# A change to a kernel

A Trainium2 kernel in Tile for eight cores. Each change is traced through the code before it is run; then its result is given, and at the end why.

## The inputs

From the reference program:

~~~python
kernel_name = 'mk_seq_postln_d1_jaxref_r4_5ff36b'
~~~

The reference program's inputs, by name, type and shape, before any split over the cores:

~~~text
L0_attn_x: bfloat16 [8, 512, 256]
L0_attn_W_disp: bfloat16 [256, 256]
L0_attn_W_val: bfloat16 [256, 256]
L0_attn_rel_pos_emb: bfloat16 [64, 16]
L0_attn_strain_fused_w: bfloat16 [32, 16]
L0_attn_strain_fused_b: bfloat16 [32]
L0_attn_pos_proj_w: bfloat16 [16, 16]
L0_attn_bond_out_w: bfloat16 [1, 16]
L0_attn_damage_out_w: bfloat16 [1, 16]
L0_attn_damage_out_b: bfloat16 [1]
L0_attn_c_proj_w: bfloat16 [256, 256]
L0_ffn_W1: bfloat16 [1024, 256]
L0_ffn_b1: bfloat16 [1024]
L0_ffn_W2: bfloat16 [256, 1024]
L0_ffn_b2: bfloat16 [256]
~~~

## The kernel

This version passes the check below.

~~~python
import concourse.bass as bass
from concourse import mybir
A = mybir.ActivationFunctionType
O = mybir.AluOpType
X = mybir.AxisListType.X
F32 = mybir.dt.float32
BF = mybir.dt.bfloat16
T = 512
PAD = 64
TP = T + PAD
DG = 16
CHUNKS = [(0, 256), (256, 256)]
EPS = 1e-5
def input_shard_spec():
    return {"L0_attn_x": (("core_a", "core_b", "hbm"), None, None)}
def view(ap, off, dims):
    return bass.AP(ap.tensor, ap.offset + off, [list(ap.ap[0])] + [list(d) for d in dims])
def kernel(tc, ins, outs):
    nc = tc.nc
    out = outs[0]
    x_d = ins["L0_attn_x"]
    with (
        tc.sbuf_pool(name="const", bufs=1) as cp,
        tc.sbuf_pool(name="work", bufs=2) as wp,
        tc.psum_pool(name="pu", bufs=2) as pu,
        tc.psum_pool(name="pl", bufs=1) as pl,
        tc.psum_pool(name="pm", bufs=2) as pm,
    ):
        xn = cp.tile([128, 4, 256], BF, name="xn")
        xr = x_d[0].rearrange("(a p) c -> p a c", p=128)
        nc.sync.dma_start(out=xn[:, 0:2, :], in_=xr[:, 0:2, :])
        wd = cp.tile([128, 2, 256], BF, name="wd")
        nc.scalar.dma_start(out=wd[:], in_=ins["L0_attn_W_disp"].rearrange("(g p) c -> p g c", p=128))
        wf = cp.tile([32, 16], BF, name="wf")
        nc.gpsimd.dma_start(out=wf[:], in_=ins["L0_attn_strain_fused_w"][:, :])
        nc.sync.dma_start(out=xn[:, 2:4, :], in_=xr[:, 2:4, :])
        rel = cp.tile([64, 16], BF, name="rel")
        nc.sync.dma_start(out=rel[:], in_=ins["L0_attn_rel_pos_emb"][:, :])
        pw = cp.tile([16, 16], BF, name="pw")
        nc.sync.dma_start(out=pw[:], in_=ins["L0_attn_pos_proj_w"][:, :])
        vec = cp.tile([128, 5], BF, name="vec")
        sb = ins["L0_attn_strain_fused_b"][:]
        for j, (t, o) in enumerate(
            [(sb, 0), (sb, 16), (ins["L0_attn_bond_out_w"][0], 0), (ins["L0_attn_damage_out_w"][0], 0)]
        ):
            nc.gpsimd.dma_start(out=vec[:, j : j + 1], in_=bass.AP(t.tensor, t.offset + o, [[0, 8], [1, 16], [1, 1]]))
        t = ins["L0_attn_damage_out_b"][:]
        nc.gpsimd.dma_start(out=vec[:, 4:5], in_=bass.AP(t.tensor, t.offset, [[0, 128], [1, 1]]))
        wv = cp.tile([128, 2, 256], BF, name="wv")
        nc.sync.dma_start(out=wv[:], in_=ins["L0_attn_W_val"].rearrange("(g p) c -> p g c", p=128))
        cw = cp.tile([128, 2, 256], BF, name="cw")
        nc.sync.dma_start(out=cw[:], in_=ins["L0_attn_c_proj_w"].rearrange("(g p) c -> p g c", p=128))
        w1 = cp.tile([128, 8, 256], BF, name="w1")
        nc.sync.dma_start(out=w1[:], in_=ins["L0_ffn_W1"].rearrange("(a p) c -> p a c", p=128))
        w2 = cp.tile([128, 2, 1024], BF, name="w2")
        nc.sync.dma_start(out=w2[:], in_=ins["L0_ffn_W2"].rearrange("(a p) f -> p a f", p=128))
        b1n = cp.tile([8, 128], BF, name="b1n")
        nc.sync.dma_start(out=b1n[:], in_=ins["L0_ffn_b1"].rearrange("(a p) -> a p", p=128))
        b2r = cp.tile([1, 256], BF, name="b2r")
        nc.sync.dma_start(out=b2r[:], in_=ins["L0_ffn_b2"].rearrange("(a c) -> a c", a=1))
        ident = cp.tile([128, 128], BF, name="ident")
        nc.vector.memset(ident[:], 1.0)
        nc.gpsimd.affine_select(ident[:], ident[:], [[-1, 128]], O.is_equal, 0.0, base=0, channel_multiplier=1)
        nident = cp.tile([128, 128], BF, name="nident")
        nc.vector.tensor_scalar(nident[:], ident[:], -1.0, None, O.mult)
        hm = cp.tile([128, 8], BF, name="hm")
        nc.vector.memset(hm[:], 1.0)
        nc.gpsimd.affine_select(hm[:], hm[:], [[-16, 8]], O.is_ge, 0.0, base=0, channel_multiplier=1)
        nc.gpsimd.affine_select(hm[:], hm[:], [[16, 8]], O.is_ge, 0.0, base=15, channel_multiplier=-1)
        xT = cp.tile([128, 2, TP], BF, name="xT")
        nc.vector.memset(xT[:, :, 0:PAD], 0.0)
        Pb = cp.tile([128, 2, TP], BF, name="Pb")
        Pd = cp.tile([128, 2, TP], BF, name="Pd")
        nc.vector.memset(Pb[:, :, 0:PAD], 0.0)
        nc.vector.memset(Pd[:, :, 0:PAD], 0.0)
        def misc(shape, dt, name):
            return pm.tile(shape, dt, name=name, tag="misc")
        wfr = cp.tile([32, 8, 16], BF, name="wfr")
        nc.vector.tensor_copy(wfr[:], view(wf[:], 0, [[0, 8], [1, 16]]))
        pf = misc([128, 32], F32, "pf")
        nc.tensor.matmul(pf[:], wfr[:].rearrange("p a b -> p (a b)"), ident[0:32, 0:32], start=True, stop=True)
        bd = cp.tile([128, 2, 8, 16], BF, name="bd")
        for ty in range(2):
            nc.vector.tensor_tensor(
                bd[:, ty], view(pf[:], ty * 16, [[0, 8], [1, 16]]), view(hm[:], 0, [[1, 8], [0, 16]]), O.mult
            )
        WcT = cp.tile([128, 2, 2, 256], BF, name="WcT")
        for ct in range(2):
            ps = misc([128, 2, 256], F32, "psw")
            for g in range(2):
                nc.tensor.matmul(
                    ps[:, g], wd[:, g, ct * 128 : (ct + 1) * 128], bd[:].rearrange("p a b c -> p (a b c)"),
                    start=True, stop=True,
                )
            nc.scalar.copy(WcT[:, ct], ps[:])
        def x_tokens(a0):
            for ct in range(2):
                ps = misc([128, 256], BF, "psx")
                for a in range(2):
                    nc.tensor.transpose(ps[:, a * 128 : (a + 1) * 128], xn[:, a0 + a, ct * 128 : (ct + 1) * 128], ident[:])
                nc.vector.tensor_copy(xT[:, ct, PAD + a0 * 128 : PAD + a0 * 128 + 256], ps[:])
            c0 = PAD + a0 * 128
            for ty, dst in ((1, Pd), (0, Pb)):
                ps = misc([128, 2, 256], F32, "psp")
                for g in range(2):
                    for ct in range(2):
                        nc.tensor.matmul(
                            ps[:, g], WcT[:, ct, g, ty * 128 : (ty + 1) * 128], xT[:, ct, c0 : c0 + 256],
                            start=ct == 0, stop=ct == 1,
                        )
                (nc.vector.tensor_copy if ty == 0 else nc.scalar.copy)(dst[:, :, c0 : c0 + 256], ps[:])
        x_tokens(0)
        vecf = cp.tile([128, 5], F32, name="vecf")
        nc.vector.tensor_copy(vecf[:], vec[:])
        hbd = cp.tile([128, 1], F32, name="hbd")
        nc.vector.tensor_scalar(hbd[:], vecf[:, 4:5], 0.5, None, O.mult)
        ps = misc([16, 64], BF, "psr")
        nc.tensor.transpose(ps[:], rel[:], ident[0:64, 0:64])
        relT = cp.tile([16, 64], BF, name="relT")
        nc.vector.tensor_copy(relT[:], ps[:])
        idr = cp.tile([16, 8, 16], BF, name="idr")
        nc.vector.tensor_copy(idr[:], view(ident[0:16, :], 0, [[0, 8], [1, 16]]))
        ps = misc([16, 128], F32, "psr2")
        nc.tensor.matmul(ps[:], pw[:], idr[:].rearrange("p a b -> p (a b)"), start=True, stop=True)
        pwT = cp.tile([16, 128], BF, name="pwT")
        nc.vector.tensor_copy(pwT[:], ps[:])
        ps = misc([128, 64], F32, "psr3")
        nc.tensor.matmul(ps[:], pwT[:], relT[:], start=True, stop=True)
        pos = cp.tile([128, 64], F32, name="pos")
        nc.vector.tensor_scalar(pos[:], ps[:], vecf[:, 0:1], None, O.add)
        WO = cp.tile([128, 2, 4, 32], BF, name="WO")
        nc.vector.memset(WO[:], 0.0)
        for ty in range(2):
            nc.vector.tensor_scalar(
                view(WO[:], ty * 128, [[40, 4], [1, 8]]), view(hm[:], 0, [[0, 4], [1, 8]]),
                vecf[:, 2 + ty : 3 + ty], None, O.mult,
            )
        ones2 = cp.tile([128, 2, 32], BF, name="ones2")
        nc.vector.memset(ones2[:], 0.0)
        nc.vector.memset(ones2[:, 0, 0:16], 1.0)
        nc.vector.memset(ones2[:, 1, 16:32], 1.0)
        Gb = [cp.tile([128, DG, 2, 256], BF, name=f"Gb{i}") for i in range(2)]
        Gd = [cp.tile([128, DG, 2, 256], BF, name=f"Gd{i}") for i in range(2)]
        for i in range(2):
            nc.gpsimd.memset(Gb[i][:, :, :, 0:64], 0.0)
            nc.gpsimd.memset(Gd[i][:, :, :, 0:64], 0.0)
        Z = cp.tile([128, 32 * 96], BF, name="Z")
        nc.gpsimd.memset(Z[:], 0.0)
        VP = [cp.tile([96, 8, 8, 2, 32], BF, name=f"VP{i}") for i in range(2)]
        for v in VP:
            nc.gpsimd.memset(v[:], 0.0)
        mW = cp.tile([2, 2, 16], BF, name="mW")
        nc.gpsimd.memset(mW[:], 0.0)
        nc.gpsimd.affine_select(mW[:], mW[:], [[-1, 2], [0, 16]], O.not_equal, 1.0, base=0, channel_multiplier=1)
        mR = cp.tile([2, 64, 32], BF, name="mR")
        nc.gpsimd.memset(mR[:], 0.0)
        nc.gpsimd.affine_select(mR[:], mR[:], [[-1, 64], [1, 32]], O.is_ge, -1e30, base=0, channel_multiplier=32)
        def prep_val():
            wvT = cp.tile([128, 2, 256], BF, name="wvT")
            cwT = cp.tile([128, 2, 256], BF, name="cwT")
            for src, dst in ((wv, wvT), (cw, cwT)):
                for ct in range(2):
                    ps = misc([128, 256], BF, "pst")
                    for g in range(2):
                        nc.tensor.transpose(ps[:, g * 128 : (g + 1) * 128], src[:, g, ct * 128 : (ct + 1) * 128], ident[:])
                    nc.vector.tensor_copy(dst[:, ct], ps[:])
            return wvT, cwT
        def prep_ffn():
            b1T = cp.tile([128, 8], F32, name="b1T")
            ps = misc([128, 8], BF, "psb1")
            nc.tensor.transpose(ps[:], b1n[:], ident[0:8, 0:8])
            nc.vector.tensor_copy(b1T[:], ps[:])
            ab = cp.tile([128, 2], F32, name="ab")
            nc.vector.tensor_reduce(ab[:, 0:1], w1[:].rearrange("p a c -> p (a c)"), X, O.add, apply_absolute_value=True)
            nc.vector.tensor_reduce(ab[:, 1:2], w2[:].rearrange("p a c -> p (a c)"), X, O.add, apply_absolute_value=True)
            onf = cp.tile([128, 128], F32, name="onf")
            nc.vector.memset(onf[:], 1.0)
            ps = misc([128, 2], F32, "psab")
            nc.tensor.matmul(ps[:], onf[:], ab[:], start=True, stop=True)
            th = cp.tile([128, 2], F32, name="th")
            nc.vector.tensor_scalar(th[:], ps[:], 1.0 / (1024 * 256), 1e-8, O.mult, O.max)
            nc.vector.tensor_scalar(th[:], th[:], 0.5, None, O.mult)
            nth = cp.tile([128, 2], F32, name="nth")
            nc.vector.tensor_scalar(nth[:], th[:], -1.0, None, O.mult)
            W1T = cp.tile([128, 2, 1024], BF, name="W1T")
            W2T = cp.tile([128, 8, 256], BF, name="W2T")
            qa = cp.tile([128, 2048], BF, name="qa")
            qb = cp.tile([128, 2048], BF, name="qb")
            for j, w in ((0, w1), (1, w2)):
                wf_ = w[:].rearrange("p a c -> p (a c)")
                nc.gpsimd.tensor_scalar(qa[:], wf_, th[:, j : j + 1], None, O.is_gt)
                nc.gpsimd.tensor_scalar(qb[:], wf_, nth[:, j : j + 1], None, O.is_lt)
                nc.gpsimd.tensor_tensor(wf_, qa[:], qb[:], O.subtract)
            for ct in range(2):
                for f4 in range(2):
                    ps = misc([128, 512], BF, "pst")
                    for f in range(4):
                        nc.tensor.transpose(ps[:, f * 128 : (f + 1) * 128], w1[:, f4 * 4 + f, ct * 128 : (ct + 1) * 128], ident[:])
                    nc.vector.tensor_copy(W1T[:, ct, f4 * 512 : (f4 + 1) * 512], ps[:])
            for f2 in range(4):
                ps = misc([128, 2, 256], BF, "pst")
                for f in range(2):
                    for dt_ in range(2):
                        ft = f2 * 2 + f
                        nc.tensor.transpose(ps[:, f, dt_ * 128 : (dt_ + 1) * 128], w2[:, dt_, ft * 128 : (ft + 1) * 128], ident[:])
                nc.vector.tensor_copy(W2T[:, f2 * 2 : f2 * 2 + 2], ps[:])
            return b1T, W1T, W2T
        ones1 = cp.tile([1, 128], BF, name="ones1")
        nc.vector.memset(ones1[:], 1.0)
        epsn = cp.tile([128, 1], F32, name="epsn")
        nc.vector.memset(epsn[:], -0.5)
        def layernorm(ps, dst):
            st = wp.tile([128, 6], F32, name="st", bufs=4)
            nc.vector.bn_stats(st[:], ps)
            mv = wp.tile([128, 2], F32, name="mv", bufs=4)
            nc.vector.bn_aggr(mv[:], st[:])
            ve = wp.tile([128, 1], F32, name="ve", bufs=4)
            nc.vector.tensor_scalar(ve[:], mv[:, 1:2], EPS, None, O.add)
            rs = wp.tile([128, 1], F32, name="rs", bufs=4)
            nc.gpsimd.tensor_tensor(rs[:], ve[:], epsn[:], O.pow)
            nc.vector.tensor_scalar(dst, ps, mv[:, 0:1], rs[:], O.subtract, O.mult)
        every = cp.tile([128, 8, 4, 256], BF, name="every")
        def scores(ci, t0, n, prepared):
            w = n // 8
            L = wp.tile([128, 64, w], F32, name="L", bufs=1)
            for j in range(64 // DG):
                gb, gd = Gb[j % 2], Gd[j % 2]
                for u in range(DG // 4):
                    d0 = j * DG + 4 * u
                    lo = max(0, d0 - t0)
                    m = n - lo
                    c0 = PAD + t0 + lo
                    U = wp.tile([128, 4, 2, 256], BF, name="U", bufs=3)
                    nc.vector.tensor_tensor(
                        U[:, :, :, lo:n],
                        view(Pb[:], c0 - d0, [[-1, 4], [TP, 2], [1, m]]),
                        view(Pb[:], c0, [[0, 4], [TP, 2], [1, m]]),
                        O.subtract,
                    )
                    for k in range(4):
                        d = d0 + k
                        nc.vector.tensor_scalar(U[:, k, :, lo:n], U[:, k, :, lo:n], pos[:, 63 - d : 64 - d], None, O.add)
                    nc.scalar.activation(gb[:, 4 * u : 4 * u + 4, :, lo:n], U[:, :, :, lo:n], A.Gelu)
                    for v in range(2):
                        ps = pu.tile([128, 2, 2, 256], F32, name="psu")
                        for neg in range(2):
                            for k in range(2):
                                d = d0 + 2 * v + k
                                nc.tensor.matmul(
                                    ps[:, k, :, lo:n], (nident if neg else ident)[:],
                                    view(Pd[:], c0 - (0 if neg else d), [[TP, 2], [1, m]]),
                                    start=neg == 0, stop=neg == 1,
                                )
                        nc.scalar.activation(
                            gd[:, 4 * u + 2 * v : 4 * u + 2 * v + 2, :, lo:n], ps[:, :, :, lo:n], A.Gelu, bias=vecf[:, 1:2]
                        )
                lb = pl.tile([128, DG, w], F32, name="lb")
                ld = pl.tile([128, DG, w], F32, name="ld")
                first = [[True] * 4, [True] * 4]
                if t0 == 0:
                    nc.tensor.matmul(
                        lb[0:32], mW[:].rearrange("p a b -> p (a b)"), mR[:, j * DG : (j + 1) * DG, :],
                        start=True, stop=False, tile_position=(0, 0),
                    )
                    first[0][0] = False
                for ty, acc, G in ((1, ld, gd), (0, lb, gb)):
                    for k in range(4):
                        for q in range(4):
                            e, g = k // 2, k % 2
                            c = 2 * q + e
                            nc.tensor.matmul(
                                acc[32 * q : 32 * q + 32], WO[:, ty, k], G[:, :, g, c * w : (c + 1) * w],
                                start=first[ty][q], stop=k == 3, tile_position=(0, 32 * q),
                            )
                            first[ty][q] = False
                th_ = wp.tile([128, DG, w], F32, name="th_", bufs=2)
                nc.scalar.activation(th_[:], ld[:], A.Tanh, bias=hbd[:], scale=0.5)
                nc.vector.scalar_tensor_tensor(L[:, j * DG : (j + 1) * DG, :], th_[:], -5.0, lb[:], O.mult, O.add)
                if j == 0 and ci == 0:
                    prepared()
            return L
        def attend(ci, t0, n, L, wvT, cwT, ffn):
            w = n // 8
            b1T, W1T, W2T = ffn
            kk = w + 64
            vp = VP[ci % 2]
            for c in range(8):
                s0 = PAD + t0 + c * w - 64
                ps = misc([128, 256], F32, "psv")
                for ct in range(2):
                    nc.tensor.matmul(ps[0:kk], xT[:, ct, s0 : s0 + kk], wvT[:, ct], start=ct == 0, stop=ct == 1)
                nc.vector.tensor_copy(
                    view(vp[:, c], 0, [[64, 8], [48, 2], [1, 16]]),
                    ps[0:kk].rearrange("p (a b c) -> p a b c", a=8, b=2),
                )
            mx = wp.tile([128, w], F32, name="mx")
            nc.vector.tensor_reduce(mx[:], L[:].rearrange("p d i -> p i d"), X, O.max)
            E = wp.tile([128, 64, w], BF, name="E", bufs=1)
            nc.vector.tensor_tensor(E[:], L[:], view(mx[:], 0, [[0, 64], [1, w]]), O.subtract)
            nc.scalar.activation(view(Z[:], 64, [[-1, 64], [kk + 1, w]]), E[:], A.Exp)
            WT = wp.tile([kk, w, 128], BF, name="WT", bufs=1)
            Zv = Z[:].rearrange("p (i s) -> p i s", s=kk)
            for b in range(w // 8):
                ps = misc([128, 8, 128], BF, "psz")
                for i in range(8):
                    nc.tensor.transpose(ps[0:kk, i], Zv[:, b * 8 + i], ident[:])
                nc.vector.tensor_copy(WT[:, b * 8 : b * 8 + 8], ps[0:kk])
            AT = misc([128, 2, n], F32, "AT")
            DT = misc([128, 2, n], F32, "DT")
            for ft in range(2):
                for e in range(2):
                    for q in range(4):
                        h = 2 * (ft * 4 + q) + e
                        nc.tensor.matmul(
                            DT[32 * q : 32 * q + 32, ft], ones2[0:kk, e],
                            view(WT[:], h, [[16, 8], [128, w]]),
                            start=e == 0, stop=e == 1, tile_position=(0, 32 * q),
                        )
            for ft in range(2):
                for c in range(8):
                    for e in range(2):
                        for q in range(4):
                            h = 2 * (ft * 4 + q) + e
                            nc.tensor.matmul(
                                AT[32 * q : 32 * q + 32, ft, c * w : (c + 1) * w], vp[:, c, ft * 4 + q, e],
                                view(WT[:], c * 16 + h, [[128, w]]),
                                start=e == 0, stop=e == 1, tile_position=(0, 32 * q),
                            )
            rc = wp.tile([128, 2, n], F32, name="rc")
            nc.vector.reciprocal(rc[:], DT[:])
            at = wp.tile([128, 2, n], BF, name="at")
            nc.vector.tensor_tensor(at[:], AT[:], rc[:], O.mult)
            nt = n // 128
            x1 = wp.tile([128, nt, 256], BF, name="x1")
            x1T = wp.tile([128, 2, n], BF, name="x1T")
            for tt in range(nt):
                ps = misc([128, 256], F32, "psy")
                for ft in range(2):
                    nc.tensor.matmul(ps[:], at[:, ft, tt * 128 : (tt + 1) * 128], cwT[:, ft], start=ft == 0, stop=False)
                nc.tensor.matmul(ps[:], ident[:], xn[:, t0 // 128 + tt], start=False, stop=True)
                layernorm(ps[:], x1[:, tt])
                ps = misc([128, 256], BF, "psx1")
                for ct in range(2):
                    nc.tensor.transpose(ps[:, ct * 128 : (ct + 1) * 128], x1[:, tt, ct * 128 : (ct + 1) * 128], ident[:])
                nc.vector.tensor_copy(x1T[:, :, tt * 128 : (tt + 1) * 128], ps[:].rearrange("p (a b) -> p a b", a=2))
            H = wp.tile([128, 8, n], BF, name="H", bufs=1)
            for f in range(8):
                ps = misc([128, n], F32, "psh")
                for ct in range(2):
                    nc.tensor.matmul(ps[:], W1T[:, ct, f * 128 : (f + 1) * 128], x1T[:, ct], start=ct == 0, stop=ct == 1)
                nc.scalar.activation(H[:, f], ps[:], A.Gelu, bias=b1T[:, f : f + 1])
            y = wp.tile([128, nt, 256], BF, name="y")
            for tt in range(nt):
                ps = misc([128, 256], F32, "pso")
                nc.tensor.matmul(ps[:], ones1[:], b2r[:], start=True, stop=False)
                nc.tensor.matmul(ps[:], ident[:], x1[:, tt], start=False, stop=False)
                for f in range(8):
                    nc.tensor.matmul(ps[:], H[:, f, tt * 128 : (tt + 1) * 128], W2T[:, f], start=False, stop=f == 7)
                layernorm(ps[:], y[:, tt])
            a0 = t0 // 128
            dst = every[:, :, a0 : a0 + nt, :].rearrange("p r a c -> p r (a c)")
            with tc.collective(replica_groups=[list(range(8))], shared_outs=[dst], sems=1) as cc:
                (recv,) = cc.sems
                inc = cc.remote_dma_broadcast_einops(
                    dst, y[:].rearrange("p a c -> p (a c)"), remote_sem=recv, repeat="R p f -> S p R f"
                )
                cc.wait_inc(recv, inc, acquire=[dst])
            for tt in range(nt):
                (nc.sync if tt % 2 else nc.scalar).dma_start(
                    out=out[:, t0 + tt * 128 : t0 + tt * 128 + 128, :].rearrange("r p c -> p r c"), in_=every[:, :, a0 + tt, :]
                )
        st = {}
        def prepared():
            x_tokens(2)
            st["v"] = prep_val()
            st["f"] = prep_ffn()
        prev = None
        for ci, (t0, n) in enumerate(CHUNKS):
            L = scores(ci, t0, n, prepared)
            attend(ci, t0, n, L, *st["v"], st["f"])
~~~

## The check

Each version is built for the chip and then run in the instruction-level simulator with its race detector on. The run must end, and the outputs must be finite and agree with the reference within bounds. A version can fail by a data race, a semaphore race, a deadlock, NaN or inf, wrong values, a read of memory that it has not written, or a refusal by the build. The simulator fills memory that was never written with NaN and refuses most reads of bytes that still belong to an earlier tile. Tile gives a tile its slot at its first write; tiles of one tag take their slots in the order in which the code first writes them, while other ready work may be reordered; a deadlock over slots is found when the kernel is built. The race detector takes semaphore waits and drains, with what follows from them, as order. Queue order serves between TensorE's matmuls and transposes, except in the row-tile case below; on another engine it does not order a compute instruction's write after an earlier compute instruction's read, whatever the distance. It also counts as data races, when nothing orders them, two engines on one PSUM bank and 32-partition quadrant, reads included; two matmuls from different row tiles of one tiling mode into one bank and quadrant; and two Pool instructions in which different Q7 cores both read or both write the same 16 partitions, the cores being counted from each operand's start partition. A wait on an engine's compute instruction covers its earlier compute instructions. Most reads of SBUF or PSUM bytes last written under another tensor's name are refused, padding included.

## Change 1, to the kernel above

~~~diff
--- before.py
+++ after.py
@@ -9,7 +9,7 @@
 PAD = 64
 TP = T + PAD
 DG = 16
-CHUNKS = [(0, 256), (256, 256)]
+CHUNKS = [(0, 256, 4), (256, 128, 8), (384, 128, 8)]
 EPS = 1e-5
 def input_shard_spec():
     return {"L0_attn_x": (("core_a", "core_b", "hbm"), None, None)}
@@ -26,36 +26,41 @@
         tc.psum_pool(name="pl", bufs=1) as pl,
         tc.psum_pool(name="pm", bufs=2) as pm,
     ):
+        warm = cp.tile([1, 1], F32, name="warm")
+        nc.vector.memset(warm[:], 0.0)
+        nc.scalar.activation(warm[:], warm[:], A.Gelu)
         xn = cp.tile([128, 4, 256], BF, name="xn")
         xr = x_d[0].rearrange("(a p) c -> p a c", p=128)
-        nc.sync.dma_start(out=xn[:, 0:2, :], in_=xr[:, 0:2, :])
+        wf = cp.tile([32, 16], BF, name="wf")
         wd = cp.tile([128, 2, 256], BF, name="wd")
-        nc.scalar.dma_start(out=wd[:], in_=ins["L0_attn_W_disp"].rearrange("(g p) c -> p g c", p=128))
-        wf = cp.tile([32, 16], BF, name="wf")
-        nc.gpsimd.dma_start(out=wf[:], in_=ins["L0_attn_strain_fused_w"][:, :])
-        nc.sync.dma_start(out=xn[:, 2:4, :], in_=xr[:, 2:4, :])
         rel = cp.tile([64, 16], BF, name="rel")
-        nc.sync.dma_start(out=rel[:], in_=ins["L0_attn_rel_pos_emb"][:, :])
         pw = cp.tile([16, 16], BF, name="pw")
-        nc.sync.dma_start(out=pw[:], in_=ins["L0_attn_pos_proj_w"][:, :])
         vec = cp.tile([128, 5], BF, name="vec")
         sb = ins["L0_attn_strain_fused_b"][:]
+        db = ins["L0_attn_damage_out_b"][:]
+        nc.sync.dma_start(out=wf[:], in_=ins["L0_attn_strain_fused_w"][:, :])
+        nc.scalar.dma_start(out=wd[:], in_=ins["L0_attn_W_disp"].rearrange("(g p) c -> p g c", p=128))
+        nc.sync.dma_start(out=xn[:, 0:2, :], in_=xr[:, 0:2, :])
+        nc.scalar.dma_start(out=pw[:], in_=ins["L0_attn_pos_proj_w"][:, :])
+        nc.sync.dma_start(out=rel[:], in_=ins["L0_attn_rel_pos_emb"][:, :])
         for j, (t, o) in enumerate(
             [(sb, 0), (sb, 16), (ins["L0_attn_bond_out_w"][0], 0), (ins["L0_attn_damage_out_w"][0], 0)]
         ):
-            nc.gpsimd.dma_start(out=vec[:, j : j + 1], in_=bass.AP(t.tensor, t.offset + o, [[0, 8], [1, 16], [1, 1]]))
-        t = ins["L0_attn_damage_out_b"][:]
-        nc.gpsimd.dma_start(out=vec[:, 4:5], in_=bass.AP(t.tensor, t.offset, [[0, 128], [1, 1]]))
+            (nc.sync if j % 2 else nc.scalar).dma_start(
+                out=vec[:, j : j + 1], in_=bass.AP(t.tensor, t.offset + o, [[0, 8], [1, 16], [1, 1]])
+            )
+        nc.sync.dma_start(out=vec[:, 4:5], in_=bass.AP(db.tensor, db.offset, [[0, 128], [1, 1]]))
+        nc.sync.dma_start(out=xn[:, 2:4, :], in_=xr[:, 2:4, :])
         wv = cp.tile([128, 2, 256], BF, name="wv")
         nc.sync.dma_start(out=wv[:], in_=ins["L0_attn_W_val"].rearrange("(g p) c -> p g c", p=128))
-        cw = cp.tile([128, 2, 256], BF, name="cw")
-        nc.sync.dma_start(out=cw[:], in_=ins["L0_attn_c_proj_w"].rearrange("(g p) c -> p g c", p=128))
         w1 = cp.tile([128, 8, 256], BF, name="w1")
         nc.sync.dma_start(out=w1[:], in_=ins["L0_ffn_W1"].rearrange("(a p) c -> p a c", p=128))
         w2 = cp.tile([128, 2, 1024], BF, name="w2")
         nc.sync.dma_start(out=w2[:], in_=ins["L0_ffn_W2"].rearrange("(a p) f -> p a f", p=128))
-        b1n = cp.tile([8, 128], BF, name="b1n")
-        nc.sync.dma_start(out=b1n[:], in_=ins["L0_ffn_b1"].rearrange("(a p) -> a p", p=128))
+        cw = cp.tile([128, 2, 256], BF, name="cw")
+        nc.sync.dma_start(out=cw[:], in_=ins["L0_attn_c_proj_w"].rearrange("(g p) c -> p g c", p=128))
+        b1r = cp.tile([1, 1024], BF, name="b1r")
+        nc.sync.dma_start(out=b1r[:], in_=ins["L0_ffn_b1"].rearrange("(a c) -> a c", a=1))
         b2r = cp.tile([1, 256], BF, name="b2r")
         nc.sync.dma_start(out=b2r[:], in_=ins["L0_ffn_b2"].rearrange("(a c) -> a c", a=1))
         ident = cp.tile([128, 128], BF, name="ident")
@@ -71,10 +76,15 @@
         nc.vector.memset(xT[:, :, 0:PAD], 0.0)
         Pb = cp.tile([128, 2, TP], BF, name="Pb")
         Pd = cp.tile([128, 2, TP], BF, name="Pd")
+        Pe = cp.tile([128, 2, T], BF, name="Pe")
         nc.vector.memset(Pb[:, :, 0:PAD], 0.0)
         nc.vector.memset(Pd[:, :, 0:PAD], 0.0)
         def misc(shape, dt, name):
             return pm.tile(shape, dt, name=name, tag="misc")
+        vecf = cp.tile([128, 5], F32, name="vecf")
+        nc.vector.tensor_copy(vecf[:], vec[:])
+        hbd = cp.tile([128, 1], F32, name="hbd")
+        nc.vector.tensor_scalar(hbd[:], vecf[:, 4:5], 0.5, None, O.mult)
         wfr = cp.tile([32, 8, 16], BF, name="wfr")
         nc.vector.tensor_copy(wfr[:], view(wf[:], 0, [[0, 8], [1, 16]]))
         pf = misc([128, 32], F32, "pf")
@@ -92,7 +102,7 @@
                     ps[:, g], wd[:, g, ct * 128 : (ct + 1) * 128], bd[:].rearrange("p a b c -> p (a b c)"),
                     start=True, stop=True,
                 )
-            nc.scalar.copy(WcT[:, ct], ps[:])
+            nc.vector.tensor_copy(WcT[:, ct], ps[:])
         def x_tokens(a0):
             for ct in range(2):
                 ps = misc([128, 256], BF, "psx")
@@ -108,12 +118,11 @@
                             ps[:, g], WcT[:, ct, g, ty * 128 : (ty + 1) * 128], xT[:, ct, c0 : c0 + 256],
                             start=ct == 0, stop=ct == 1,
                         )
-                (nc.vector.tensor_copy if ty == 0 else nc.scalar.copy)(dst[:, :, c0 : c0 + 256], ps[:])
-        x_tokens(0)
-        vecf = cp.tile([128, 5], F32, name="vecf")
-        nc.vector.tensor_copy(vecf[:], vec[:])
-        hbd = cp.tile([128, 1], F32, name="hbd")
-        nc.vector.tensor_scalar(hbd[:], vecf[:, 4:5], 0.5, None, O.mult)
+                nc.vector.tensor_copy(dst[:, :, c0 : c0 + 256], ps[:])
+                if ty == 1:
+                    nc.vector.tensor_scalar(
+                        Pe[:, :, c0 - PAD : c0 - PAD + 256], ps[:], vecf[:, 1:2], None, O.subtract
+                    )
         ps = misc([16, 64], BF, "psr")
         nc.tensor.transpose(ps[:], rel[:], ident[0:64, 0:64])
         relT = cp.tile([16, 64], BF, name="relT")
@@ -128,6 +137,7 @@
         nc.tensor.matmul(ps[:], pwT[:], relT[:], start=True, stop=True)
         pos = cp.tile([128, 64], F32, name="pos")
         nc.vector.tensor_scalar(pos[:], ps[:], vecf[:, 0:1], None, O.add)
+        x_tokens(0)
         WO = cp.tile([128, 2, 4, 32], BF, name="WO")
         nc.vector.memset(WO[:], 0.0)
         for ty in range(2):
@@ -135,24 +145,34 @@
                 view(WO[:], ty * 128, [[40, 4], [1, 8]]), view(hm[:], 0, [[0, 4], [1, 8]]),
                 vecf[:, 2 + ty : 3 + ty], None, O.mult,
             )
-        ones2 = cp.tile([128, 2, 32], BF, name="ones2")
-        nc.vector.memset(ones2[:], 0.0)
-        nc.vector.memset(ones2[:, 0, 0:16], 1.0)
-        nc.vector.memset(ones2[:, 1, 16:32], 1.0)
+        onec = cp.tile([128, 1], BF, name="onec")
+        nc.vector.memset(onec[:], 1.0)
         Gb = [cp.tile([128, DG, 2, 256], BF, name=f"Gb{i}") for i in range(2)]
         Gd = [cp.tile([128, DG, 2, 256], BF, name=f"Gd{i}") for i in range(2)]
         for i in range(2):
             nc.gpsimd.memset(Gb[i][:, :, :, 0:64], 0.0)
             nc.gpsimd.memset(Gd[i][:, :, :, 0:64], 0.0)
-        Z = cp.tile([128, 32 * 96], BF, name="Z")
-        nc.gpsimd.memset(Z[:], 0.0)
+        g0b = cp.tile([128, 1], F32, name="g0b")
+        nc.scalar.activation(g0b[:], pos[:, 63:64], A.Gelu)
+        g0d = cp.tile([128, 1], F32, name="g0d")
+        nc.scalar.activation(g0d[:], vecf[:, 1:2], A.Gelu)
+        Zs = {}
+        for w in sorted({n // 8 for _, n, _ in CHUNKS}):
+            Zs[w] = cp.tile([128, w * (w + 64)], BF, name=f"Z{w}")
+            nc.gpsimd.memset(Zs[w][:], 0.0)
         VP = [cp.tile([96, 8, 8, 2, 32], BF, name=f"VP{i}") for i in range(2)]
-        for v in VP:
-            nc.gpsimd.memset(v[:], 0.0)
+        nc.gpsimd.memset(VP[0][0:64, 0:2], 0.0)
+        vpad = cp.tile([128, 4, 8, 2, 32], BF, name="vpad")
+        nc.gpsimd.memset(vpad[:], 0.0)
+        Sel = cp.tile([128, 8, 2, 128], BF, name="Sel")
+        nc.gpsimd.memset(Sel[:], 1.0)
+        nc.gpsimd.affine_select(
+            Sel[:], Sel[:], [[-16, 8], [-8, 2], [-1, 8], [0, 16]], O.is_equal, 0.0, base=0, channel_multiplier=1
+        )
         mW = cp.tile([2, 2, 16], BF, name="mW")
         nc.gpsimd.memset(mW[:], 0.0)
         nc.gpsimd.affine_select(mW[:], mW[:], [[-1, 2], [0, 16]], O.not_equal, 1.0, base=0, channel_multiplier=1)
-        mR = cp.tile([2, 64, 32], BF, name="mR")
+        mR = wp.tile([2, 64, 32], BF, name="mR", tag="WT", bufs=1)
         nc.gpsimd.memset(mR[:], 0.0)
         nc.gpsimd.affine_select(mR[:], mR[:], [[-1, 64], [1, 32]], O.is_ge, -1e30, base=0, channel_multiplier=32)
         def prep_val():
@@ -164,12 +184,30 @@
                     for g in range(2):
                         nc.tensor.transpose(ps[:, g * 128 : (g + 1) * 128], src[:, g, ct * 128 : (ct + 1) * 128], ident[:])
                     nc.vector.tensor_copy(dst[:, ct], ps[:])
-            return wvT, cwT
+            for a in range(4):
+                ps = misc([128, 256], F32, "psv")
+                for ct in range(2):
+                    nc.tensor.matmul(
+                        ps[:], xT[:, ct, PAD + a * 128 : PAD + a * 128 + 128], wvT[:, ct], start=ct == 0, stop=ct == 1
+                    )
+                nc.vector.tensor_copy(
+                    view(vpad[:, a], 0, [[64, 8], [48, 2], [1, 16]]), ps[:].rearrange("p (a b c) -> p a b c", a=8, b=2)
+                )
+            return cwT
+        def windows(ci):
+            t0, n, _ = CHUNKS[ci]
+            w = n // 8
+            for c in range(8):
+                base = t0 + c * w - 64
+                s0 = max(0, base)
+                while s0 < base + w + 64:
+                    s1 = min(base + w + 64, (s0 // 128 + 1) * 128)
+                    p0 = s0 % 128
+                    nc.sync.dma_start(
+                        out=VP[ci % 2][s0 - base : s1 - base, c], in_=vpad[p0 : p0 + s1 - s0, s0 // 128]
+                    )
+                    s0 = s1
         def prep_ffn():
-            b1T = cp.tile([128, 8], F32, name="b1T")
-            ps = misc([128, 8], BF, "psb1")
-            nc.tensor.transpose(ps[:], b1n[:], ident[0:8, 0:8])
-            nc.vector.tensor_copy(b1T[:], ps[:])
             ab = cp.tile([128, 2], F32, name="ab")
             nc.vector.tensor_reduce(ab[:, 0:1], w1[:].rearrange("p a c -> p (a c)"), X, O.add, apply_absolute_value=True)
             nc.vector.tensor_reduce(ab[:, 1:2], w2[:].rearrange("p a c -> p (a c)"), X, O.add, apply_absolute_value=True)
@@ -184,13 +222,15 @@
             nc.vector.tensor_scalar(nth[:], th[:], -1.0, None, O.mult)
             W1T = cp.tile([128, 2, 1024], BF, name="W1T")
             W2T = cp.tile([128, 8, 256], BF, name="W2T")
-            qa = cp.tile([128, 2048], BF, name="qa")
-            qb = cp.tile([128, 2048], BF, name="qb")
+            qa = wp.tile([128, 2048], BF, name="qa", tag="E", bufs=1)
+            qb = wp.tile([128, 2048], BF, name="qb", tag="H", bufs=1)
             for j, w in ((0, w1), (1, w2)):
                 wf_ = w[:].rearrange("p a c -> p (a c)")
                 nc.gpsimd.tensor_scalar(qa[:], wf_, th[:, j : j + 1], None, O.is_gt)
                 nc.gpsimd.tensor_scalar(qb[:], wf_, nth[:, j : j + 1], None, O.is_lt)
                 nc.gpsimd.tensor_tensor(wf_, qa[:], qb[:], O.subtract)
+            return W1T, W2T
+        def turn_ffn(W1T, W2T):
             for ct in range(2):
                 for f4 in range(2):
                     ps = misc([128, 512], BF, "pst")
@@ -204,8 +244,7 @@
                         ft = f2 * 2 + f
                         nc.tensor.transpose(ps[:, f, dt_ * 128 : (dt_ + 1) * 128], w2[:, dt_, ft * 128 : (ft + 1) * 128], ident[:])
                 nc.vector.tensor_copy(W2T[:, f2 * 2 : f2 * 2 + 2], ps[:])
-            return b1T, W1T, W2T
-        ones1 = cp.tile([1, 128], BF, name="ones1")
+        ones1 = cp.tile([1, 256], BF, name="ones1")
         nc.vector.memset(ones1[:], 1.0)
         epsn = cp.tile([128, 1], F32, name="epsn")
         nc.vector.memset(epsn[:], -0.5)
@@ -220,40 +259,55 @@
             nc.gpsimd.tensor_tensor(rs[:], ve[:], epsn[:], O.pow)
             nc.vector.tensor_scalar(dst, ps, mv[:, 0:1], rs[:], O.subtract, O.mult)
         every = cp.tile([128, 8, 4, 256], BF, name="every")
-        def scores(ci, t0, n, prepared):
+        def scores(ci, t0, n, du, hooks):
             w = n // 8
+            kd = 1 if n == 256 else 256 // n
             L = wp.tile([128, 64, w], F32, name="L", bufs=1)
             for j in range(64 // DG):
-                gb, gd = Gb[j % 2], Gd[j % 2]
-                for u in range(DG // 4):
-                    d0 = j * DG + 4 * u
+                gb = Gb[j % 2][:, :, :, 0:n]
+                gd = Gd[j % 2][:, :, :, 0:n]
+                if j == 0:
+                    for G, g0 in ((gb, g0b), (gd, g0d)):
+                        nc.gpsimd.tensor_copy(G[:, 0], view(g0[:], 0, [[0, 2], [0, n]]))
+                for u in range(DG // du):
+                    k0 = du * u
+                    d0 = j * DG + k0
                     lo = max(0, d0 - t0)
                     m = n - lo
                     c0 = PAD + t0 + lo
-                    U = wp.tile([128, 4, 2, 256], BF, name="U", bufs=3)
+                    f = 1 if d0 == 0 else 0
+                    U = wp.tile([128, du, 2, n], BF, name="U", bufs=3)
                     nc.vector.tensor_tensor(
-                        U[:, :, :, lo:n],
-                        view(Pb[:], c0 - d0, [[-1, 4], [TP, 2], [1, m]]),
-                        view(Pb[:], c0, [[0, 4], [TP, 2], [1, m]]),
+                        U[:, f:, :, lo:n],
+                        view(Pb[:], c0 - d0 - f, [[-1, du - f], [TP, 2], [1, m]]),
+                        view(Pb[:], c0, [[0, du - f], [TP, 2], [1, m]]),
                         O.subtract,
                     )
-                    for k in range(4):
+                    for k in range(f, du):
                         d = d0 + k
                         nc.vector.tensor_scalar(U[:, k, :, lo:n], U[:, k, :, lo:n], pos[:, 63 - d : 64 - d], None, O.add)
-                    nc.scalar.activation(gb[:, 4 * u : 4 * u + 4, :, lo:n], U[:, :, :, lo:n], A.Gelu)
-                    for v in range(2):
-                        ps = pu.tile([128, 2, 2, 256], F32, name="psu")
+                    nc.scalar.activation(gb[:, k0 + f : k0 + du, :, lo:n], U[:, f:, :, lo:n], A.Gelu)
+                    for v in range(du // (2 * kd)):
+                        ps = pu.tile([128, 2, 512 // (2 * n), 2, n], F32, name="psu")
+                        fv = f if v == 0 else 0
                         for neg in range(2):
-                            for k in range(2):
-                                d = d0 + 2 * v + k
+                            for b in range(2):
+                                k = k0 + (2 * v + b) * kd
+                                d = j * DG + k
+                                fb = fv if b == 0 else 0
+                                if fb == kd:
+                                    continue
+                                rhs = (
+                                    view(Pe[:], c0 - PAD, [[0, kd - fb], [T, 2], [1, m]]) if neg
+                                    else view(Pd[:], c0 - d - fb, [[-1, kd - fb], [TP, 2], [1, m]])
+                                )
                                 nc.tensor.matmul(
-                                    ps[:, k, :, lo:n], (nident if neg else ident)[:],
-                                    view(Pd[:], c0 - (0 if neg else d), [[TP, 2], [1, m]]),
+                                    ps[:, b, fb:, :, lo:n], (nident if neg else ident)[:], rhs,
                                     start=neg == 0, stop=neg == 1,
                                 )
-                        nc.scalar.activation(
-                            gd[:, 4 * u + 2 * v : 4 * u + 2 * v + 2, :, lo:n], ps[:, :, :, lo:n], A.Gelu, bias=vecf[:, 1:2]
-                        )
+                        pv = ps[:].rearrange("p b k g t -> p (b k) g t")
+                        ka = k0 + 2 * v * kd
+                        nc.scalar.activation(gd[:, ka + fv : ka + 2 * kd, :, lo:n], pv[:, fv:, :, lo:n], A.Gelu)
                 lb = pl.tile([128, DG, w], F32, name="lb")
                 ld = pl.tile([128, DG, w], F32, name="ld")
                 first = [[True] * 4, [True] * 4]
@@ -276,27 +330,21 @@
                 th_ = wp.tile([128, DG, w], F32, name="th_", bufs=2)
                 nc.scalar.activation(th_[:], ld[:], A.Tanh, bias=hbd[:], scale=0.5)
                 nc.vector.scalar_tensor_tensor(L[:, j * DG : (j + 1) * DG, :], th_[:], -5.0, lb[:], O.mult, O.add)
-                if j == 0 and ci == 0:
-                    prepared()
+                if (ci, j) in hooks:
+                    hooks[ci, j]()
             return L
-        def attend(ci, t0, n, L, wvT, cwT, ffn):
+        def attend(ci, t0, n, L, cwT, ffn):
             w = n // 8
-            b1T, W1T, W2T = ffn
+            W1T, W2T = ffn
+            last = ci == len(CHUNKS) - 1
+            ve = nc.vector if last else nc.gpsimd
             kk = w + 64
             vp = VP[ci % 2]
-            for c in range(8):
-                s0 = PAD + t0 + c * w - 64
-                ps = misc([128, 256], F32, "psv")
-                for ct in range(2):
-                    nc.tensor.matmul(ps[0:kk], xT[:, ct, s0 : s0 + kk], wvT[:, ct], start=ct == 0, stop=ct == 1)
-                nc.vector.tensor_copy(
-                    view(vp[:, c], 0, [[64, 8], [48, 2], [1, 16]]),
-                    ps[0:kk].rearrange("p (a b c) -> p a b c", a=8, b=2),
-                )
+            Z = Zs[w]
             mx = wp.tile([128, w], F32, name="mx")
             nc.vector.tensor_reduce(mx[:], L[:].rearrange("p d i -> p i d"), X, O.max)
             E = wp.tile([128, 64, w], BF, name="E", bufs=1)
-            nc.vector.tensor_tensor(E[:], L[:], view(mx[:], 0, [[0, 64], [1, w]]), O.subtract)
+            ve.tensor_tensor(E[:], L[:], view(mx[:], 0, [[0, 64], [1, w]]), O.subtract)
             nc.scalar.activation(view(Z[:], 64, [[-1, 64], [kk + 1, w]]), E[:], A.Exp)
             WT = wp.tile([kk, w, 128], BF, name="WT", bufs=1)
             Zv = Z[:].rearrange("p (i s) -> p i s", s=kk)
@@ -305,31 +353,30 @@
                 for i in range(8):
                     nc.tensor.transpose(ps[0:kk, i], Zv[:, b * 8 + i], ident[:])
                 nc.vector.tensor_copy(WT[:, b * 8 : b * 8 + 8], ps[0:kk])
+            SM = misc([128, w], F32, "SM")
+            for i in range(w):
+                nc.tensor.matmul(SM[:, i : i + 1], WT[:, i], onec[0:kk], start=True, stop=True)
+            rc = wp.tile([128, w], BF, name="rc")
+            nc.vector.reciprocal(rc[:], SM[:])
             AT = misc([128, 2, n], F32, "AT")
-            DT = misc([128, 2, n], F32, "DT")
-            for ft in range(2):
-                for e in range(2):
-                    for q in range(4):
-                        h = 2 * (ft * 4 + q) + e
-                        nc.tensor.matmul(
-                            DT[32 * q : 32 * q + 32, ft], ones2[0:kk, e],
-                            view(WT[:], h, [[16, 8], [128, w]]),
-                            start=e == 0, stop=e == 1, tile_position=(0, 32 * q),
-                        )
             for ft in range(2):
                 for c in range(8):
                     for e in range(2):
                         for q in range(4):
                             h = 2 * (ft * 4 + q) + e
                             nc.tensor.matmul(
-                                AT[32 * q : 32 * q + 32, ft, c * w : (c + 1) * w], vp[:, c, ft * 4 + q, e],
+                                AT[32 * q : 32 * q + 32, ft, c * w : (c + 1) * w], vp[0:kk, c, ft * 4 + q, e],
                                 view(WT[:], c * 16 + h, [[128, w]]),
                                 start=e == 0, stop=e == 1, tile_position=(0, 32 * q),
                             )
-            rc = wp.tile([128, 2, n], F32, name="rc")
-            nc.vector.reciprocal(rc[:], DT[:])
+            RT = misc([128, 2, n], F32, "RT")
+            for ft in range(2):
+                for c in range(8):
+                    nc.tensor.matmul(RT[:, ft, c * w : (c + 1) * w], Sel[:, c, ft], rc[:], start=True, stop=True)
+            rr = wp.tile([128, 2, n], F32, name="rr")
+            (nc.scalar.copy if last else nc.vector.tensor_copy)(rr[:], RT[:])
             at = wp.tile([128, 2, n], BF, name="at")
-            nc.vector.tensor_tensor(at[:], AT[:], rc[:], O.mult)
+            nc.vector.tensor_tensor(at[:], AT[:], rr[:], O.mult)
             nt = n // 128
             x1 = wp.tile([128, nt, 256], BF, name="x1")
             x1T = wp.tile([128, 2, n], BF, name="x1T")
@@ -344,15 +391,19 @@
                     nc.tensor.transpose(ps[:, ct * 128 : (ct + 1) * 128], x1[:, tt, ct * 128 : (ct + 1) * 128], ident[:])
                 nc.vector.tensor_copy(x1T[:, :, tt * 128 : (tt + 1) * 128], ps[:].rearrange("p (a b) -> p a b", a=2))
             H = wp.tile([128, 8, n], BF, name="H", bufs=1)
-            for f in range(8):
-                ps = misc([128, n], F32, "psh")
-                for ct in range(2):
-                    nc.tensor.matmul(ps[:], W1T[:, ct, f * 128 : (f + 1) * 128], x1T[:, ct], start=ct == 0, stop=ct == 1)
-                nc.scalar.activation(H[:, f], ps[:], A.Gelu, bias=b1T[:, f : f + 1])
+            nf = 1024 // n
+            for f0 in range(0, 8, nf):
+                ps = pu.tile([128, nf, n], F32, name="psh", tag="psu")
+                for f in range(nf):
+                    fs = slice((f0 + f) * 128, (f0 + f + 1) * 128)
+                    nc.tensor.matmul(ps[:, f], b1r[:, fs], ones1[:, 0:n], start=True, stop=False)
+                    for ct in range(2):
+                        nc.tensor.matmul(ps[:, f], W1T[:, ct, fs], x1T[:, ct], start=False, stop=ct == 1)
+                nc.scalar.activation(H[:, f0 : f0 + nf], ps[:], A.Gelu)
             y = wp.tile([128, nt, 256], BF, name="y")
             for tt in range(nt):
                 ps = misc([128, 256], F32, "pso")
-                nc.tensor.matmul(ps[:], ones1[:], b2r[:], start=True, stop=False)
+                nc.tensor.matmul(ps[:], ones1[:, 0:128], b2r[:], start=True, stop=False)
                 nc.tensor.matmul(ps[:], ident[:], x1[:, tt], start=False, stop=False)
                 for f in range(8):
                     nc.tensor.matmul(ps[:], H[:, f, tt * 128 : (tt + 1) * 128], W2T[:, f], start=False, stop=f == 7)
@@ -370,11 +421,19 @@
                     out=out[:, t0 + tt * 128 : t0 + tt * 128 + 128, :].rearrange("r p c -> p r c"), in_=every[:, :, a0 + tt, :]
                 )
         st = {}
-        def prepared():
+        def second_half():
             x_tokens(2)
-            st["v"] = prep_val()
+        def values():
+            st["c"] = prep_val()
+            windows(0)
+        def ffn_quant():
             st["f"] = prep_ffn()
-        prev = None
-        for ci, (t0, n) in enumerate(CHUNKS):
-            L = scores(ci, t0, n, prepared)
-            attend(ci, t0, n, L, *st["v"], st["f"])
+        def ffn_turn():
+            turn_ffn(*st["f"])
+        hooks = {
+            (0, 0): second_half, (0, 1): lambda: (values(), ffn_quant()), (0, 3): ffn_turn,
+            (1, 0): lambda: windows(1), (2, 0): lambda: windows(2),
+        }
+        for ci, (t0, n, du) in enumerate(CHUNKS):
+            L = scores(ci, t0, n, du, hooks)
+            attend(ci, t0, n, L, st["c"], st["f"])
~~~

### Trace

1. Hunks in order.
- `CHUNKS` becomes (0,256,4), (256,128,8), (384,128,8).
- `warm` is added and loads are reordered; `b1r` replaces `b1n`/`b1T`.
- `Pe` is added. `vecf`/`hbd` move up, and `x_tokens(0)` moves after `pos`.
- `onec`, `g0b`, `g0d`, `Zs`, `vpad` and `Sel` are added; `mR` goes to tag "WT".
- `prep_val` fills `vpad`, and `windows` copies it into `VP` by DMA.
- `qa`/`qb` go to tags "E"/"H"; `turn_ffn` is split off.
- `scores` skips d=0, takes `du` and computes `kd` from `n`.
- `attend` uses `SM`, bf16 `rc`, `RT`, `rr`, and `psh` under tag "psu".
- Hooks are rescheduled, and three collectives run instead of two.

2. Early code. `warm` is memset before its activation. `x_tokens` now reads `vecf[:, 1:2]`; `nc.vector.tensor_copy(vecf[:], vec[:])` stands earlier, and the five DMAs fill all five columns of `vec`. `Pe` = Pd − b, so `nident` adds −Pd + b; the sum Pd(t−d) − Pd(t) + b matches the old bias. Only a bf16 rounding differs.

3. d=0 path. The old k=0 row gives gelu(`pos[:,63]`) and gelu(`vecf[:,1]`), constant over t. `g0b` and `g0d` are those values, and Pool copies them into `G[:, 0]` at j=0 of every chunk. Is an unwritten PSUM row read? Chunk 0, u=0, v=0: b=0 has fb=1=kd, so `continue`, and bank 0 stays unwritten; the activation reads `pv[:, 1:]`, bank 1 only. Chunk 1 (n=128, kd=2): b=0 writes `ps[:,0,1:]` and the read starts at row 1. Nothing unwritten is read.

4. `psu` shapes. n=256: [2,1,2,256] fp32 is 4096 bytes, two banks. n=128: [2,2,2,128], again 4096, with each b on one bank. `start=neg == 0` opens each bank once and neg=1 adds the same region. For du=8, v runs 0..1 and k reaches k0+6 with two rows each, covering 8. `Pe` starts at c0−PAD = t0+lo with row step T, in bounds at 512.

5. G columns below `lo`. Chunk 0, j=3, d0=60: columns 0..59 are from the memset or from j=1, finite and masked by `mR`. Chunks 1 and 2 have lo=0, because t0 ≥ 256.

6. Tag sharing. `mR` (4096 bytes) is read by matmuls only at t0==0, j=0..3; `WT` (8192 bytes) is first written in attend(0), after all of them. `qa` and `qb` are used in hook (0,1); `E` and `H` are first written in attend(0). None of the earlier tenants is read after its successor, so single slots do not form a cycle.

7. `windows`. Chunk 0, w=32: c=0 has base −64 and fills rows 64..95; c=1 fills 32..95; c=2 onward all 96. The missing rows 0..63 at c=0 and 0..31 at c=1 come from `memset(VP[0][0:64, 0:2], 0.0)`. Chunk 1, w=16, c=0: base 192 takes tokens 192..255 then 256..271, giving rows 0..79. Is `VP[1]`, now without a memset, read beyond row 79? `vp[0:kk, ...]` with kk=80 closes it. Chunk 2 overwrites rows 0..79 of `VP[0]` in hook (2,0), after attend(0)'s reads in program order; Tile tracks that write after read. `vpad` is filled for all four a after `x_tokens(2)` at (0,0).

8. Z. w=16 has 1280 elements; the largest index is 64+15·81=1279. w=32 tops at 64+31·97=3071 of 3072. The band is identical on reuse, and the rest stays at the memset zero.

9. Denominator. `SM[:, i]` has `WT[:, i]` as [kk,128] stationary and `onec[0:kk]` moving, giving sums at partition 16c+h. `Sel` keeps p = 16c+8ft+hh for column hh·16+r. An AT row 32q+16e+r carries head 8ft+2q+e, so hh=2q+e agrees. `rr` brings RT to SBUF, so the product has only AT in PSUM. A bf16 reciprocal costs about 0.2–0.4 percent, no accumulation.
`Sel[:]` has free dims 8,2,128 while the select pattern has four, 8,2,8,16: 2048 elements both ways over contiguous bytes. Whether the builder demands equal shapes, the Trainium skill does not say; its operand layout has four step/count pairs. This remains open.

10. `psh`. [nf,n] is 4096 bytes, in the same two-bank slot. n=256 puts two groups in a bank. Each starts with the bias matmul `start=True`, which clears the bank's bits; the Trainium skill's PSUM page makes that harmful only to a group still open. Could f=1's bias matmul, ready before `x1T`, slip ahead of f=0's W1T matmuls? They share one tile and bank, and Tile keeps TensorE accesses of one bank in queue order. In code order group 0 has closed.

11. PSUM slots. pu 2×2, pl 2, pm 2 makes eight banks. In attend, SM is released by `reciprocal`, then AT and RT hold the two misc slots until `at`. `RT` needs only `rc`, so nothing waits in a circle.

12. SBUF space, with 32-byte padding. Constants: G tiles 65536; VP 16384; every 16384; Zs 8704; vpad and Sel 8192; w1 and w2 8192; W1T and W2T 8192; xT, Pb, Pd 6912; Pe 2048; xn 2048; b1r 2048; WcT 2048; wd, wv, cw, wvT, cwT 5120; the remainder 4768. Sum 156576.
Work: WT 8192, L 8192, U 12288, th_ 4096, E 4096, H 4096, rr 4096, at/x1/x1T/y 8192, small 896. Sum 54144.
Total 210720 against about 208 KiB, leaving about 2,100 bytes. The SBUF page gives that size as approximate; the old version sat about 2.4 KB lower.

13. Engines. `E` on Pool reads and writes SBUF only, and every Pool operand starts at partition 0, so the cores match. `scalar.copy` of RT is legal. The local `ve` in attend does not reach layernorm's own.

14. Third collective. `every` slices are disjoint (a0 = 0, 2, 3). `y` has two slots, so chunk 2 reuses chunk 0's; the release depends on the broadcast that read it. The lines behind `remote_dma_broadcast_einops` are not shown.

15. Weighing. No certain fault emerged. The riskiest new access is the `VP` read without a full memset, closed by `vp[0:kk, ...]` together with `windows` and the narrow memset. Lesser risks are the four-dim select on `Sel` and the reuse of `y`. The forecast is a pass.

Verdict before the run: it passes the check (chance of passing: 75 in 100).

### Result

The version was refused by the build.

~~~text
ValueError: Not accumulating in float32! This might be a precision bug. Fix or silence `with nc.allow_low_precision(reason=...):`
~~~

## Trying a fix

The message complains of a result that is not float32 and prints neither a line nor an operand, so the place is inferred from the code. The change turns `rc` from an F32 tile into `rc = wp.tile([128, w], BF, name="rc")` and lets `nc.vector.reciprocal(rc[:], SM[:])` write it. That is the only reciprocal, and it formerly wrote F32. The tensor_reduce outputs `ab` and `mx` are F32, as are the outputs of all plain matmuls; the BF transposes and elementwise BF writes have forms that the passing version already used. So the reciprocal's BF output is likely what is refused. A repair has to compute it in float32, yet `Sel` is BF and an F32 `Sel` would need 4096 more bytes than step 12 leaves room for. Hence an F32 reciprocal tile, rounded afterwards by a copy into the matmul operand `rc`. No other reciprocal or reduction needs the same change.

~~~diff
--- before.py
+++ after.py
@@ -357,6 +357,8 @@
             for i in range(w):
                 nc.tensor.matmul(SM[:, i : i + 1], WT[:, i], onec[0:kk], start=True, stop=True)
+            rf = wp.tile([128, w], F32, name="rf")
+            nc.vector.reciprocal(rf[:], SM[:])
             rc = wp.tile([128, w], BF, name="rc")
-            nc.vector.reciprocal(rc[:], SM[:])
+            nc.vector.tensor_copy(rc[:], rf[:])
             AT = misc([128, 2, n], F32, "AT")
             for ft in range(2):
~~~

The reciprocal now writes F32, and `rc` is an ordinary BF copy for the `Sel` matmuls. `rf` takes 128 bytes in each of two slots, 256 in all, against the roughly 2,100 that step 12 leaves. `SM` is still released by the reciprocal, so the misc slots keep their order. The BF rounding of the factor stays, within a fraction of a percent. The refusal came before scheduling, so a fault in slots, space or races may still show; a pass is likelier. Chance of passing: 77 in 100.

The patched version passed the check.

The pass confirms that the fp32 reciprocal clears the refusal and that nothing it hid fails the check; the patched version was not run on a chip. The patch only quiets the check: VectorE computes in fp32 internally, so the reciprocal is rounded to bf16 with or without it, and the `Sel` matmuls still read a bf16 `rc`. The message itself offers `nc.allow_low_precision` as well, so writing the reciprocal in float32 was not the only way past it. It costs one copy and 256 bytes. The cause's "4096 more bytes than step 12 leaves room for" is wrong: 4096 is the growth of `Sel`, about 2,000 above the roughly 2,100 left.

## Why change 1 failed

The deciding rule is the builder's: `reciprocal` is checked for a float32 output, although it sums nothing. It comes from the message and from the run that passed once only this output and the copy after it had changed. Before the change the lines were protected by `rc = wp.tile([128, 2, n], F32, name="rc")`; the denominators themselves are summed in fp32 in either version.

On a chip. The build refuses this version, so no program exists and nothing reaches a chip.

The trace in hindsight. Step 9 stood on the line and closed it wrongly: "A bf16 reciprocal costs about 0.2–0.4 percent, no accumulation." It weighed only the size of the rounding, and did not ask whether the builder accepts a bf16 output of `reciprocal`. The diff shows the dtype change at an instruction that had always written fp32. That was the place to suspect a refusal, although the printed code alone does not say that `reciprocal` is among the checked instructions.

The percentage itself holds as a bound: one rounding to bf16 is at most about 0.4 percent.

The question that step 9 left open, the four-dimension select on `Sel`, is answered by the patched version, which keeps those lines and passes. Step 12 gives the remaining constants only as a lump, but the printed tiles add up to its 4768 bytes and to its total of 210720. Its figure for the old version is off: the same count puts that version 2656 bytes lower, not about 2.4 KB. Step 11 holds `RT` too long: its last reader is the copy into `rr`, so only `AT` keeps its slot until `at`.

To carry over. When a VectorE `reciprocal` is given an output tile that is not float32, suspect a refusal by the build, although the instruction sums nothing. Keep its output in fp32 and round it in a separate copy where a narrower operand is needed, or, where the rounding is acceptable, silence the check with `nc.allow_low_precision` as the message offers.
